# A change to a kernel

A Trainium2 kernel in raw Bass. Each change is traced through the code before it is run; then its result is given, and at the end why.

## The inputs

The reference program's inputs, by name, type and shape:

~~~text
x: float32 [8, 256, 512]
ctx_2048: float32 [8, 256, 512]
L0_xattn_Wh: float32 [4, 128, 128]
L0_xattn_wg_w: float32 [512, 512]
L0_xattn_wo_w: float32 [512, 512]
L0_xattn_gn_gamma: float32 [512]
L0_xattn_gn_beta: float32 [512]
L0_ffn_w1: float32 [1408, 512]
L0_ffn_w2: float32 [512, 1408]
L0_ffn_w3: float32 [1408, 512]
L1_xattn_Wi: float32 [1536, 16]
L1_xattn_bi: float32 [16]
L1_xattn_Wf: float32 [1536, 16]
L1_xattn_bf: float32 [16]
L1_xattn_ln_scale: float32 [512]
L1_ffn_norm_w: float32 [512]
L1_ffn_gate_w: float32 [32, 512]
L1_ffn_w13: float32 [32, 512, 512]
L1_ffn_w2: float32 [32, 256, 512]
L1_ffn_shared_gate_w: float32 [512, 256]
L1_ffn_shared_up_w: float32 [512, 256]
L1_ffn_shared_down_w: float32 [256, 512]
~~~

## The kernel

This version passes the check below. Parts that the changes do not touch are left out, as marked.

~~~python
from contextlib import ExitStack, contextmanager
import numpy as np
import concourse.bass as bass
from concourse import mybir
ALU = mybir.AluOpType
ACT = mybir.ActivationFunctionType
AX = mybir.AxisListType
F32 = mybir.dt.float32
F32R = mybir.dt.float32r
BF16 = mybir.dt.bfloat16
I32 = mybir.dt.int32
U32 = mybir.dt.uint32
ds = bass.ds
P = 128
B, S, D = 8, 256, 512
KD = D // P
CB = S // P
T = B * S
NT = T // P
# ... lines 20 to 33 left out
NE, TOPK, FI = 32, 4, 256
# ... lines 35 to 39 left out
class Steps:
    def __init__(self, eng, sem):
        self.eng, self.sem, self.n, self.base = eng, sem, 0, 0
    def did(self, ins):
        ins.then_inc(self.sem, 1)
        self.n += 1
    def settle(self):
        self.eng.wait_ge(self.sem, self.base + self.n)
# ... lines 48 to 51 left out
    def loop(self, lo, hi, per):
        before = self.n
# ... lines 54 to 58 left out
def shape_constants():
# ... lines 60 to 65 left out
    first = dect[:P].reshape(P, H0 * S)
# ... lines 67 to 69 left out
    ident = np.eye(P, dtype=np.float32)
    future = np.where(r[:, None] <= r[None, :], 0.0, MASKED).astype(np.float32)
    before = (r[:, None] < r[None, :]).astype(np.float32)
# ... lines 73 to 78 left out
def program(nc, a, out, upto=99):
    with ExitStack() as top:
        held = [ExitStack(), []]
        def sem(name):
            held[1].append(held[0].enter_context(nc.semaphore(name)))
            return held[1][-1]
# ... lines 85 to 97 left out
        def psum(st, name, shape, dt=F32):
            return st.enter_context(nc.psum_tensor(name, shape, dt))
        def sbuf(st, name, shape, dt=F32):
            return st.enter_context(nc.sbuf_tensor(name, shape, dt))
        x = sbuf(top, "x_res", [P, NT, D])
        ident = sbuf(top, "ident", [P, P])
        powers = sbuf(top, "powers", [P, 2])
        x_rows = a["x"].rearrange("b (c p) d -> p (b c) d", p=P)
        y_d = [scratch_dram(f"y_d{s}", [T + P + NE, D]) for s in range(2)]
        ctx_rows = a["ctx_2048"].rearrange("b (c p) d -> p (b c) d", p=P)
        with ExitStack() as st:
# ... lines 109 to 111 left out
            with ExitStack() as sr:
                retention(nc, sr, sem, sbuf, psum, a, x, x_rows, ctx_rows, ident, powers, tern, w_mean, raw, upto)
            if upto >= 2:
                bit_ffn(nc, st, sem, sbuf, psum, x, ident, powers, tern, w_mean)
        clear_semaphores()
        if upto >= 3:
            with ExitStack() as st:
                mlstm(nc, st, sem, sbuf, psum, scratch_dram, a, x, ctx_rows, ident, powers, upto)
        if upto >= 4:
            with ExitStack() as st:
                experts(nc, st, sem, sbuf, psum, scratch_dram, y_d, a, x, ident, powers, out)
# ... lines 123 to 130 left out
class Norm:
# ... lines 132 to 149 left out
    def power(self, pool, powers, n, lanes):
        pool.wait_ge(self.var_ready, n)
        self.nc.gpsimd.tensor_tensor(self.rstd[:, 0:lanes], self.ve[:, 0:lanes],
                                     powers[:, 0:1].to_broadcast([P, lanes]), ALU.pow).then_inc(self.rstd_ready, 1)
def retention(nc, st, sem, sbuf, psum, a, x, x_rows, ctx_rows, ident, powers, tern, w_mean, raw, upto):
# ... lines 155 to 165 left out
    def load_raw(eng, j, dst):
        src = a[f"L0_ffn_{names[j]}"].rearrange("(j p) d -> p j d", p=P)
        eng.dma_start(dst[:].rearrange("p (j d) -> p j d", j=src.shape[1]), src).then_inc(raw_in[j], 16)
# ... lines 169 to 171 left out
    def mean(pool, steps, j):
# ... lines 173 to 176 left out
        nc.gpsimd.tensor_tensor(wrec[:, j:j + 1], m, powers[:, 1:2], ALU.pow).then_inc(mean_ready, 1)
# ... lines 178 to 187 left out
    with ExitStack() as sa:
# ... lines 189 to 212 left out
        def _(sp):
            sp.dma_start(x[:, 0:CB, :], x_rows[:, 0:CB, :]).then_inc(x_in[0], 16)
            sp.dma_start(ident[:], a["consts"][:, C_ID:C_ID + P]).then_inc(ident_in, 16)
# ... lines 216 to 230 left out
        def _(pool):
            steps = Steps(pool, pool_step)
            nc.gpsimd.memset(zeros[:], 0.0).then_inc(fill_done, 1)
            nc.gpsimd.memset(powers[:, 0:1], -0.5).then_inc(fill_done, 1)
            nc.gpsimd.memset(powers[:, 1:2], -1.0).then_inc(fill_done, 1)
# ... lines 236 to 306 left out
        def _(pe):
# ... lines 308 to 321 left out
            def turn(dst, src, done):
                for k in range(KD):
                    last = nc.tensor.transpose(dst[:, k * P:(k + 1) * P], src[:, k * P:(k + 1) * P], ident[:])
                last.then_inc(done, 1)
# ... lines 326 to 371 left out
    with ExitStack() as sb_:
# ... lines 373 to 444 left out
        def _(act):
# ... lines 446 to 454 left out
            def rest(lo, hi):
                with act.Fori(lo, hi) as b:
                    act.wait_ge(p_ps, 2 * b)
                    batch(b)
# ... lines 459 to 496 left out
def bit_ffn(nc, st, sem, sbuf, psum, x, ident, powers, tern, w_mean):
# ... lines 498 to 548 left out
    def after(eng, semaphore, value):
        if not isinstance(value, int) or value > 0:
            eng.wait_ge(semaphore, value)
# ... lines 552 to 587 left out
    def _(pe):
# ... lines 589 to 624 left out
        def tile(t, par):
# ... lines 626 to 629 left out
            more = not isinstance(t, int) or t + 1 < NT
# ... lines 631 to 634 left out
            if not first:
                if more:
# ... lines 637 to 642 left out
        tiles(pe.Fori, tile, tile, tile)
# ... lines 644 to 646 left out
    def _(act):
        for n, (pieces, dst) in enumerate(jobs):
            if n % 2:
                act.wait_ge(wt_ps, n + 1)
                nc.scalar.copy(dst, (tab, tbb)[n % 2][:, 0:len(pieces), :]).then_inc(wt_sb[n % 2], 1)
# ... lines 652 to 663 left out
        def copy_x(t, par):
            act.wait_ge(xqt_ps, t + 1)
            nc.scalar.copy(xqt[:, par], tbb[:, 0:KD, :]).then_inc(xqt_sb, 1)
# ... lines 667 to 672 left out
        def copy_h(t):
            act.wait_ge(hta_ps, t + 1)
            nc.scalar.copy(hqt[:, 0:KA, :], tab[:, 0:KA, :]).then_inc(hta_sb, 1)
            act.wait_ge(htb_ps, t + 1)
            nc.scalar.copy(hqt[:, KA:KF, :], tbb[:, 0:KF - KA, :]).then_inc(htb_sb, 1)
        def tile(t, par):
            inner = not isinstance(t, int)
# ... lines 680 to 696 left out
        tiles(act.Fori, tile, tile, tile)
# ... lines 698 to 700 left out
    def _(dve):
        steps = Steps(dve, dve_step)
        nc.vector.tensor_copy(identb[:], ident[:]).then_inc(idb_ready, 1)
# ... lines 704 to 742 left out
        def tile(t, par):
            inner = not isinstance(t, int)
# ... lines 745 to 768 left out
def mlstm(nc, st, sem, sbuf, psum, scratch_dram, a, x, ctx_rows, ident, powers, upto):
# ... lines 770 to 778 left out
    with ExitStack() as sa:
# ... lines 780 to 786 left out
        ring = [psum(sa, f"m_ring{i}", [P, 512]) for i in range(5)]
# ... lines 788 to 795 left out
        def _(sp):
# ... lines 797 to 815 left out
            with sp.Fori(0, B // 2 - 1) as i:
# ... lines 817 to 825 left out
        def _(pool):
            with pool.Fori(0, B) as b:
                norm.power(pool, powers, b + 1, CB)
        @block.vector
        def _(dve):
# ... lines 831 to 834 left out
            def normalise(b):
                norm.stats(steps, [x[:, ds(CB * b + c, 1), :] for c in range(CB)], LN_EPS)
                dve.wait_ge(norm.rstd_ready, b + 1)
                if not isinstance(b, int) or b:
# ... lines 839 to 842 left out
            def copies(b, u, i):
                if not isinstance(i, int) or i:
# ... lines 845 to 861 left out
        def _(act):
            def batch(b, u, i):
                if not isinstance(i, int) or i:
                    act.wait_ge(stored[u], 64 * i)
                for c in range(CB):
                    act.wait_ge(xt_ps, 2 * b + c + 1)
                    nc.scalar.copy(qt[:, u, :, c * P:(c + 1) * P],
# ... lines 869 to 874 left out
            with act.Fori(1, B // 2) as i:
# ... lines 876 to 878 left out
        def _(pe):
            def batch(b, u, i, first=False):
                for c in range(CB):
# ... lines 882 to 884 left out
                    for k in range(KD):
                        last = nc.tensor.transpose(ring[2 * c][:, k * P:(k + 1) * P], xn[:, c, k * P:(k + 1) * P], ident[:])
# ... lines 887 to 891 left out
                    for k in range(KD):
                        last = nc.tensor.transpose(ring[2 * c + 1][:, k * P:(k + 1) * P], cx[:, u, c, k * P:(k + 1) * P], ident[:])
# ... lines 894 to 906 left out
            with pe.Fori(1, B // 2) as i:
                for u in range(2):
                    batch(2 * i + u, u, i)
    with ExitStack() as sg:
        names = ("ig", "fg", "soft", "cum", "g", "m", "negm", "fl", "zero")
        ig, fg, soft, cum, g, m, negm, fl, zero = (sbuf(sg, "d_" + n, [BH, S]) for n in names)
        tg = psum(sg, "d_tg", [P, 512])
# ... lines 914 to 949 left out
        def _(pe):
            for n, (src, ready) in enumerate(((g, g_ready), (fl, fl_ready))):
                pe.wait_ge(ready, 1)
                for c in range(CB):
                    last = nc.tensor.transpose(tg[:, (2 * n + c) * P:(2 * n + c + 1) * P], src[:, c * P:(c + 1) * P], ident[:])
                last.then_inc(t_ps, 1)
    with ExitStack() as sh:
# ... lines 957 to 973 left out
        qk = psum(sh, "h_qk", [P, HG, 512])
        pvb = [psum(sh, f"h_pv{i}", [P, CB, HG + WIDE - 1, W]) for i in range(2)]
        cst_in = sem("h_cst_in")
        ld = [sem(f"h_ld{u}") for u in range(2)]
        (fills, dve_step, g_staged, v_staged, masked, d_ready, qk_ps, c_ready, pv_ps, h_sb, h_read, hc_in, hc_ready,
         sq_ready, var_ready, rs_ready, pool_step, x_added) = (
            sem("h_" + n) for n in ("fills", "dve_step", "g_staged", "v_staged", "masked", "d_ready", "qk_ps",
# ... lines 981 to 984 left out
        OPEN = 2
        HH = HG // 2
        def after(eng, semaphore, value):
            if not isinstance(value, int) or value > 0:
                eng.wait_ge(semaphore, value)
        def batches(eng, first, middle, last):
            first(0, 0, 0)
            with eng(0, B // 2 - 1) as i:
# ... lines 993 to 996 left out
        def _(sp):
# ... lines 998 to 1012 left out
            with sp.Fori(0, B // 2 - 1) as i:
# ... lines 1014 to 1017 left out
        def _(pool):
            steps = Steps(pool, pool_step)
            nc.gpsimd.memset(va[:], 1.0).then_inc(fills, 1)
# ... lines 1021 to 1025 left out
            def finish(b, u):
# ... lines 1027 to 1033 left out
                nc.gpsimd.tensor_tensor(rs[:].rearrange("p c h -> p (c h)"), var[:].rearrange("p c h -> p (c h)"),
                                        powers[:, 0:1].to_broadcast([P, CB * NH]), ALU.pow).then_inc(rs_ready, 1)
# ... lines 1036 to 1039 left out
            for opened in (hc_ready, rs_ready, x_added):
                pool.sem_inc(opened, OPEN)
# ... lines 1042 to 1046 left out
        def _(act):
            def stage_g(b, m, u):
                act.wait_ge(ld[u], LOADS * m + LOADS)
                after(act, c_ready, 2 * NG * (b - 1))
                nc.scalar.copy(gst[:, u], g_t[:, :, ds(b * NH, NH)]).then_inc(g_staged, 1)
            def stage_v(b, u):
                nc.scalar.copy(va[:, u, :, 0:NH, 0:DH], cx[:, u].rearrange("p c (h e) -> p c h e", e=DH)).then_inc(v_staged, 1)
# ... lines 1054 to 1064 left out
            def take(b, k, u):
# ... lines 1066 to 1068 left out
                nc.scalar.copy(hr[:, u, :, HG * k:HG * (k + 1), :], pvb[k % 2][:, :, 0:HG, :]).then_inc(h_sb, 1)
# ... lines 1070 to 1073 left out
            def batch(b, m, u, first=False, final=False):
                for k in range(NG):
                    if k < NG - 1:
                        decays(b, k + 1, u)
                    elif not final:
# ... lines 1079 to 1086 left out
                if not final:
                    stage_v(b + 1, 1 - u)
            act.wait_ge(fills, 1)
# ... lines 1090 to 1092 left out
            batches(act.Fori, lambda *v: batch(*v, first=True), batch, lambda *v: batch(*v, final=True))
# ... lines 1094 to 1096 left out
        def _(pe):
# ... lines 1098 to 1129 left out
            batches(pe.Fori, lambda *v: batch(*v, first=True), batch, batch)
            values(B - 1, NG - 1, 1)
        @block.vector
        def _(dve):
# ... lines 1134 to 1169 left out
            def batch(b, m, u, first=False, final=False):
                for k in range(NG):
# ... lines 1172 to 1174 left out
                    elif not final:
# ... lines 1176 to 1180 left out
            dve.sem_inc(h_read, OPEN)
            dve.sem_inc(var_ready, OPEN)
            mask(0, 0, 0)
            mask(0, 1, 0)
            batches(lambda lo, hi: steps.loop(lo, hi, 12), lambda *v: batch(*v, first=True), batch,
                    lambda *v: batch(*v, final=True))
            divide(B - 1, 1)
            variance(B - 1)
def experts(nc, st, sem, sbuf, psum, scratch_dram, y_d, a, x, ident, powers, out):
    r_d = scratch_dram("r_d", [T, D + NE + 1])
    logits = sbuf(st, "logits", [P, NT, NE])
# ... lines 1192 to 1200 stand in the diff
    w2_in = [sem(f"w2_in{u}") for u in range(2)]
    def load_w13(eng, e, u):
        eng.dma_start(w13[:, u], a["L1_ffn_w13"][ds(e, 1)].rearrange("e (k p) f -> p (e k) f", p=P)).then_inc(w13_in[u], 16)
    def load_w2(eng, e, u):
        eng.dma_start(w2[:, u], a["L1_ffn_w2"][ds(e, 1)].rearrange("e (k p) f -> p (e k) f", p=P)).then_inc(w2_in[u], 16)
    with ExitStack() as sa:
# ... lines 1207 to 1221 left out
        tbank = [psum(sa, f"e_t{c}", [P, 512]) for c in range(CB)]
        lbank = psum(sa, "e_l", [P, 512])
        gbank = psum(sa, "e_g", [P, KI, S])
        ubank = psum(sa, "e_u", [P, KI, S])
        dbank = [psum(sa, f"e_d{c}", [P, D]) for c in range(CB)]
        norm = Norm(nc, sa, sem, sbuf, "ln3", CB)
        (e_in, w_in, gwt_ps, gwt_sb, dve_step, xl_ready, base_ready, ms_ready, me_ready, rr_ready, r_ready, r_free,
         r_ps, rt_sb, l_ps, l_sb, g_ps, u_ps, sil_ready, av_ready, d_ps, added) = (
            sem("e_" + n) for n in ("in", "w_in", "gwt_ps", "gwt_sb", "dve_step", "xl_ready", "base_ready", "ms_ready",
                                    "me_ready", "rr_ready", "r_ready", "r_free", "r_ps", "rt_sb", "l_ps", "l_sb",
                                    "g_ps", "u_ps", "sil_ready", "av_ready", "d_ps", "added"))
        r_out = [sem(f"e_r_out{u}") for u in range(2)]
        OPEN = 2
        block = sa.enter_context(nc.Block())
        @block.sync
        def _(sp):
# ... lines 1238 to 1246 left out
            sp.sem_inc(r_free, OPEN)
            with sp.Fori(0, B // 2) as i:
                for u in range(2):
                    b = 2 * i + u
                    sp.wait_ge(r_ready, b + 1)
                    sp.dma_start(r_d[ds(S * b, S), 0:D].rearrange("(c p) d -> p c d", p=P), r[:, u]).then_inc(r_out[u], 16)
                    sp.wait_ge(r_out[u], 16 * i + 16)
                    sp.sem_inc(r_free, 1)
        @block.gpsimd
        def _(pool):
            pool.sem_inc(base_ready, OPEN)
            with pool.Fori(0, B) as b:
                norm.power(pool, powers, b + 1, CB)
                pool.wait_ge(me_ready, b + 1)
                nc.gpsimd.tensor_tensor(rr[:], me[:], powers[:, 0:1].to_broadcast([P, CB]), ALU.pow).then_inc(rr_ready, 1)
# ... lines 1262 to 1265 left out
        def _(dve):
            steps = Steps(dve, dve_step)
            dve.sem_inc(av_ready, OPEN)
# ... lines 1269 to 1295 left out
            def residual(b):
# ... lines 1297 to 1301 left out
                last.then_inc(added, 1)
            dve.sem_inc(added, 1)
            dve.sem_inc(l_sb, 1)
# ... lines 1305 to 1317 left out
        def _(act):
            def squares(b):
                act.wait_ge(xl_ready, b + 1)
                for c in range(CB):
                    act.wait_ge(ms_ready, CB * b + c) if not (isinstance(b, int) and b == 0 and c == 0) else None
                    nc.scalar.activation(sq[:], xl[:, c, :], ACT.Square, accum_out=ms[:, c:c + 1]).then_inc(ms_ready, 1)
            def turned(b, u):
                act.wait_ge(r_ps, OPEN + b + 1)
                act.wait_ge(u_ps, OPEN + b - 1)
                for c in range(CB):
                    last = nc.scalar.copy(rt[:, u, :, c * P:(c + 1) * P], tbank[c][:].rearrange("p (k n) -> p k n", n=P))
                last.then_inc(rt_sb, 1)
# ... lines 1330 to 1333 left out
            act.sem_inc(sil_ready, OPEN)
            squares(0)
            turned(0, 0)
            squares(1)
            silu(0)
            turned(1, 1)
            with act.Fori(0, B // 2 - 1) as i:
                for u in range(2):
# ... lines 1342 to 1344 left out
                    turned(b + 1, u)
            silu(B - 1)
        @block.tensor
        def _(pe):
            pe.wait_ge(e_in, 32)
            for k in range(KD):
                last = nc.tensor.transpose(lbank[:, k * NE:(k + 1) * NE], gw[:, k * P:(k + 1) * P], ident[0:NE, 0:NE])
            last.then_inc(gwt_ps, 1)
            for opened in (r_ps, d_ps, u_ps):
                pe.sem_inc(opened, OPEN)
            pe.wait_ge(gwt_sb, 1)
            pe.wait_ge(w_in, 48)
            def turn(b, u):
                pe.wait_ge(r_ready, b + 1)
                for c in range(CB):
                    for k in range(KD):
                        last = nc.tensor.transpose(tbank[c][:, k * P:(k + 1) * P], r[:, u, c, k * P:(k + 1) * P], ident[:])
                last.then_inc(r_ps, 1)
# ... lines 1363 to 1377 left out
            def down(b, u):
                pe.wait_ge(av_ready, OPEN + b + 1)
                pe.wait_ge(added, b + 1)
# ... lines 1381 to 1385 left out
            turn(0, 0)
            up(0, 0)
            turn(1, 1)
            with pe.Fori(0, B // 2 - 1) as i:
                for u in range(2):
                    b = 2 * i + 1 + u
                    up(b, 1 - u)
                    turn(b + 1, u)
# ... lines 1394 to 1397 left out
    with ExitStack() as sr:
# ... lines 1399 to 1404 left out
        ef = sbuf(sr, "rt_ef", [P, NT, TOPK])
        ex = sbuf(sr, "rt_ex", [P, NT, NE])
        es = sbuf(sr, "rt_es", [P, NT])
        oh = sbuf(sr, "rt_oh", [P, TOPK, NT, NE])
# ... lines 1409 to 1412 left out
        prod = sbuf(sr, "rt_prod", [P, TOPK, NT, NE])
        pk = sbuf(sr, "rt_pk", [P, NT, TOPK])
        pi = sbuf(sr, "rt_pi", [P, NT, TOPK], I32)
        li = sbuf(sr, "rt_li", [P, NT, TOPK], I32)
        bi = sbuf(sr, "rt_bi", [P, NT, TOPK], I32)
        lo = sbuf(sr, "rt_lo", [P, NT * TOPK])
        hi = sbuf(sr, "rt_hi", [P, NT * TOPK])
        ohlo = sbuf(sr, "rt_ohlo", [P, 2, TOPK, P])
        ohhi = sbuf(sr, "rt_ohhi", [P, 2, TOPK, P])
        rank_bank = psum(sr, "rt_rank", [P, 512])
        cnt_bank = psum(sr, "rt_cnt", [P, 512])
# ... lines 1424 to 1430 stand in the diff
        ends = sbuf(sr, "rt_ends", [P, NE])
        past = sbuf(sr, "rt_past", [P, NE])
# ... lines 1433 to 1435 left out
        first = sbuf(sr, "rt_first", [P, 1])
# ... lines 1437 to 1440 left out
        lost = sbuf(sr, "rt_lost", [P, NT, NE])
# ... lines 1442 to 1451 left out
        empty = sbuf(sr, "rt_empty", [P, P])
        bef, iota, tok = cst[:, 0:P], cst[:, P:2 * P], cst[:, 2 * P:2 * P + NT]
# ... lines 1454 to 1460 stand in the diff
        @block.sync
        def _(sp):
            sp.dma_start(cst[:], a["consts"][:, C_BEF:C_ALL]).then_inc(cst_in, 16)
            sp.dma_start(y_d[0][0:T, :].rearrange("(c p) d -> p c d", p=P), x[:]).then_inc(base_out, 16)
            sp.wait_ge(fills, 3)
            sp.dma_start(y_d[1][0:T, :].rearrange("(p q) d -> p q d", p=P),
                         zero_row[:].unsqueeze(1).to_broadcast([P, NT, D])).then_inc(base_out, 16)
            sp.wait_ge(w_ready, 1)
            sp.dma_start(r_d[:, D:].rearrange("(t p) e -> p t e", p=P), weights[:]).then_inc(base_out, 16)
            for s in range(2):
                sp.dma_start(y_d[s][T + P:, :], zero_row[0:NE, :]).then_inc(base_out, 16)
            sp.wait_ge(base_out, 80)
        @block.gpsimd
        def _(pool):
            nc.gpsimd.memset(onesb[:], 1.0).then_inc(fills, 1)
            nc.gpsimd.memset(zerob[:], 0.0).then_inc(fills, 1)
            nc.gpsimd.memset(zero_row[:], 0.0).then_inc(fills, 1)
        @block.scalar
# ... lines 1479 to 1487 stand in the diff
            pe.wait_ge(fills, 2)
            nc.tensor.matmul(tab[:], zerob[:], zerob[:], start=True, stop=False, skip_group_check=True)
# ... lines 1490 to 1493 left out
            for n in range(4):
                last = nc.tensor.matmul(tile_bank[:, n], utile_w[:, n], ident[:], start=True, stop=True)
# ... lines 1496 to 1506 stand in the diff
                    for k in range(TOPK):
                        last = nc.tensor.matmul(tab[:], ohlo[:, u, k, :], ohhi[:, u, k, :], start=False, stop=False,
# ... lines 1509 to 1511 left out
            nc.tensor.transpose(turn_bank[:], token_of[:], ident[:]).then_inc(turn_ps, 1)
# ... lines 1513 to 1516 left out
        def _(dve):
# ... lines 1518 to 1528 left out
            steps.then(nc.vector.tensor_copy(ef[:], i8[:, :, 0:TOPK]))
            for k in range(TOPK):
# ... lines 1531 to 1544 left out
            dve.sem_inc(w_ready, 1)
# ... lines 1546 to 1553 left out
            steps.then(nc.vector.tensor_scalar(tiles_i[:], tiles_i[:], P.bit_length() - 1, None, ALU.arith_shift_right))
            steps.then(nc.vector.tensor_copy(tiles[:], tiles_i[:]))
            steps.then(nc.vector.tensor_tensor(tiles[:], tiles[:], over[:], ALU.add))
            steps.did(nc.vector.tensor_scalar(unit[:], tok[:, 0:1], float(T), None, ALU.add))
            steps.then(nc.vector.tensor_tensor_scan(ends[:], tiles[:], offs[:, 0, :], 0.0, ALU.add, ALU.add))
            steps.did(nc.vector.tensor_scalar(utile[:], ends[:, NE - 1:NE], -1.0, None, ALU.add))
            steps.did(nc.vector.tensor_tensor(starts[:], ends[:], tiles[:], ALU.subtract))
            steps.then(nc.vector.tensor_scalar(past[:], ends[:], unit[:], None, ALU.is_le))
# ... lines 1562 to 1568 stand in the diff
            steps.did(nc.vector.tensor_scalar(late[:], utile[:], float(RT), None, ALU.is_ge))
            steps.did(nc.vector.tensor_scalar(spare[:], first[:], float(P), None, ALU.add))
            steps.then(nc.vector.tensor_scalar(wcol[:], first[:], -1.0, float(NE), ALU.mult, ALU.add))
# ... lines 1572 to 1581 left out
            dve.sem_inc(mask_ready, 1)
# ... lines 1583 to 1587 left out
            steps.then(nc.vector.tensor_tensor(lost[:], offs[:], weights[:, :, 0:NE], ALU.mult))
            nc.vector.scalar_tensor_tensor(lost[:], lost[:], float(2 ** -20), mask[:], ALU.mult, ALU.mult).then_inc(lost_ready, 1)
            for k in range(TOPK):
                steps.did(nc.vector.tensor_tensor(prod[:, k], oh[:, k], pos[:], ALU.mult))
            steps.settle()
            for k in range(TOPK):
# ... lines 1594 to 1598 left out
            steps.then(nc.vector.tensor_scalar(bi[:], pi[:], P.bit_length() - 1, None, ALU.arith_shift_right))
            steps.did(nc.vector.tensor_copy(lo[:], flat(li)))
            steps.then(nc.vector.tensor_copy(hi[:], flat(bi)))
            with dve.Fori(0, NT // 2) as i:
                for u in range(2):
                    t = 2 * i + u
                    dve.wait_ge(hot_used, t + 1)
                    for k in range(TOPK):
                        c = ds(TOPK * t + k, 1)
# ... lines 1608 to 1614 left out
            steps.did(nc.vector.tensor_scalar(final_row[:], tile_bank[:, 2, :], lead[:], float(T), ALU.mult, ALU.add))
# ... lines 1616 to 1624 left out
            steps.did(nc.vector.tensor_copy(route[:, 0], token_of[:]))
            dve.wait_ge(same_ps, 1)
            steps.then(nc.vector.tensor_copy(route[:, 1], same_bank[:]))
    with ExitStack() as se:
# ... lines 1629 to 1649 stand in the diff
                                    "xt_hi", "xt_lo", "h_ps", "gs_ready", "av_ready", "at_ps", "at_hi", "at_lo",
                                    "eo_ps", "eo_sb"))
# ... lines 1652 to 1703 stand in the diff
                sp.wait_ge(w13_in[u], 16 * i + 16)
                sp.wait_ge(w2_in[u], 16 * i + 16)
                sp.sem_inc(w_ready, 1)
            with sp.Fori(0, NE // 2 - 1) as i:
# ... lines 1708 to 1712 left out
                    sp.wait_ge(w2_lo, e + 1)
                    load_w2(sp, e + 2, u)
            for u in range(2):
# ... lines 1716 to 1725 stand in the diff
                hi, lo = xt[s]
                pe.wait_ge(w13_lo, e + 1)
# ... lines 1728 to 1733 left out
            def turn_act(i, s):
                pe.wait_ge(av_ready, OPEN + 2 * i + s + 1)
                for f in range(KI):
                    last = nc.tensor.transpose(abank[s][:, f * P:(f + 1) * P], av[s][:, f * P:(f + 1) * P], ident[:])
                last.then_inc(at_ps, 1)
            def down(i, s, e, between=None):
# ... lines 1740 to 1743 left out
                pe.wait_ge(eo_sb, OPEN + 2 * i + s - 1)
                for f in range(KI):
                    nc.tensor.matmul(obank[s][:], hi[:, f, :], w2p[0][:, at, f, :], start=f == 0, stop=False)
                    nc.tensor.matmul(obank[s][:], hi[:, f, :], w2p[1][:, at, f, :], start=False, stop=False)
# ... lines 1748 to 1750 left out
                for f in range(KI):
                    last = nc.tensor.matmul(obank[s][:], lo[:, f, :], w2p[0][:, at, f, :], start=False, stop=f == KI - 1)
# ... lines 1753 to 1767 stand in the diff
                    for s in range(2):
                        up(i + 1, s, following[s])
            n = last_of(pe)
            first = experts_of(0)
# ... lines 1772 to 1787 stand in the diff
                act.wait_ge(av_ready, OPEN + 2 * i + s - 1)
                nc.scalar.activation(gs[s][:], hbank[s][:, 0:FI], ACT.Silu).then_inc(gs_ready, 1)
            def turned_act(i, s):
                act.wait_ge(at_ps, OPEN + 2 * i + s + 1)
# ... lines 1792 to 1815 stand in the diff
                return nc.vector.tensor_tensor(dst, src, hi.bitcast(F32), ALU.subtract)
            def turned(i, s):
                dve.wait_ge(xt_hi, 2 * i + s + 1)
                lo_part(xt[s][1][:], xbank[s][:].rearrange("p (k n) -> p k n", n=P), xt[s][0][:]).then_inc(xt_lo, 1)
# ... lines 1820 to 1828 left out
            def at_first_unit(j, code):
                with dve.If(code < (NE - 2) * STRIDE):
                    with dve.If(code % STRIDE == 0):
                        dve.wait_ge(eo_ps, OPEN + j)
                        split(code // STRIDE + 2)
            def gated(i, s):
                dve.wait_ge(gs_ready, 2 * i + s + 1)
                dve.wait_ge(at_ps, OPEN + 2 * i + s - 1)
                nc.vector.scalar_tensor_tensor(av[s][:], gs[s][:], rw[:, s:s + 1], hbank[s][:, FI:2 * FI],
                                               ALU.mult, ALU.mult).then_inc(av_ready, 1)
# ... lines 1839 to 1865 stand in the diff
            sem("c_" + n) for n in ("final_in", "final_ready", "lost_ps", "paired", "summed", "stored"))
        block = sc.enter_context(nc.Block())
        def rows(dram, c):
# ... lines 1869 to 1875 stand in the diff
                sp.wait_ge(summed, c + 1)
                sp.dma_start(rows(out.rearrange("b s d -> (b s) d"), c),
                             parts[:, 0, c * R:(c + 1) * R, :]).then_inc(stored, 16)
# ... lines 1879 to 1885 stand in the diff
        def _(pe):
            pe.wait_ge(final_ready, 1)
            for c in range(CH):
# ... lines 1889 to 1900 stand in the diff
                dve.wait_ge(part_in[c], 32)
                nc.vector.tensor_tensor(mine, mine, other, ALU.add).then_inc(paired, 1)
                dve.wait_ge(paired, c + 1)
                dve.wait_ge(lost_ps, c + 1)
                nc.vector.tensor_tensor(mine, mine, lost_y[c % 2][:], ALU.add).then_inc(summed, 1)
# ... lines 1906 to 1921 left out
~~~

## The check

Each version is built for the chip and then run in the instruction-level simulator with its race detector on. The run must end, and the outputs must be finite and agree with the reference within bounds. A version can fail by a data race, a semaphore race, a deadlock, NaN or inf, wrong values, a read of memory that it has not written, or a refusal by the build. The simulator fills memory that was never written with NaN and refuses most reads of bytes that still belong to an earlier tile. The race detector takes semaphore waits and drains, with what follows from them, as order. Queue order serves between TensorE's matmuls and transposes, except in the row-tile case below; on another engine it does not order a compute instruction's write after an earlier compute instruction's read, whatever the distance. It also counts as data races, when nothing orders them, two engines on one PSUM bank and 32-partition quadrant, reads included; two matmuls from different row tiles of one tiling mode into one bank and quadrant; and two Pool instructions in which different Q7 cores both read or both write the same 16 partitions, the cores being counted from each operand's start partition. A wait on an engine's compute instruction covers its earlier compute instructions. Most reads of SBUF or PSUM bytes last written under another tensor's name are refused, padding included.

## Change 1, to the kernel above

~~~diff
--- before.py
+++ after.py
@@ -1192,9 +1192,8 @@
     route = sbuf(st, "route", [P, 2, ROUTES], I32)
     unit_tile = sbuf(st, "unit_tile", [P, ROUTES], I32)
     unit_col = sbuf(st, "unit_col", [P, ROUTES], I32)
-    lost_t = sbuf(st, "lost_t", [NE, T])
+    lost_t = sbuf(st, "lost_t", [P, NT // 4, P])
     last_round = sbuf(st, "last_round", [P, 1], I32)
-    carry = sbuf(st, "carry", [P, 2])
     w13 = sbuf(st, "w13", [P, 2, KD, 2 * FI])
     w2 = sbuf(st, "w2", [P, 2, KI, D])
     w13_in = [sem(f"w13_in{u}") for u in range(2)]
@@ -1424,7 +1423,7 @@
         tab = psum(sr, "rt_tab", [P, P])
         turn_bank = psum(sr, "rt_turn", [P, P])
         tile_bank = psum(sr, "rt_tile", [P, 4, P])
-        lost_bank = [psum(sr, f"rt_lost{h}", [NE, 4 * P]) for h in range(2)]
+        lost_bank = psum(sr, "rt_lost_bank", [P, NT // 4, P])
         same_bank = psum(sr, "rt_same", [P, P])
         tiles = sbuf(sr, "rt_tiles", [P, NE])
         tiles_i = sbuf(sr, "rt_tiles_i", [P, NE], I32)
@@ -1454,7 +1453,7 @@
         cst_in, dve_step, step2, ex_in, ex_ready, mask_ready, ranked, hot_ready, hot_used, tile_ps = (
             sem("rt_" + n) for n in ("cst_in", "dve_step", "step2", "ex_in", "ex_ready", "mask_ready", "ranked",
                                      "hot_ready", "hot_used", "tile_ps"))
-        lost_ready, lost_ps, lost_sb = (sem("rt_" + n) for n in ("lost_ready", "lost_ps", "lost_sb"))
+        lost_ready, lost_ps = (sem("rt_" + n) for n in ("lost_ready", "lost_ps"))
         fills, base_out, w_ready, turn_ps, token_ready, turned_ready, same_ps = (
             sem("rt_" + n) for n in ("fills", "base_out", "w_ready", "turn_ps", "token_ready", "turned_ready", "same_ps"))
         block = sr.enter_context(nc.Block())
@@ -1479,9 +1478,8 @@
         def _(act):
             act.wait_ge(ex_in, 1)
             nc.scalar.activation(ex[:], ex[:], ACT.Exp).then_inc(ex_ready, 1)
-            for h in range(NT // 4):
-                act.wait_ge(lost_ps, h + 1)
-                nc.scalar.copy(lost_t[:, 4 * h * P:4 * (h + 1) * P], lost_bank[h % 2][:]).then_inc(lost_sb, 1)
+            act.wait_ge(lost_ps, 1)
+            nc.scalar.copy(lost_t[:], lost_bank[:])
         @block.tensor
         def _(pe):
             pe.sem_inc(hot_used, 2)
@@ -1496,11 +1494,8 @@
             last.then_inc(tile_ps, 1)
             pe.wait_ge(lost_ready, 1)
             for h in range(NT // 4):
-                if h >= 2:
-                    pe.wait_ge(lost_sb, h - 1)
-                for t in range(4):
-                    last = nc.tensor.transpose(lost_bank[h % 2][:, t * P:(t + 1) * P], lost[:, 4 * h + t, :], ident[:])
-                last.then_inc(lost_ps, 1)
+                last = nc.tensor.transpose(lost_bank[:, h, :], lost[:, 4 * h:4 * h + 4, :].rearrange("p t e -> p (t e)"), ident[:])
+            last.then_inc(lost_ps, 1)
             with pe.Fori(0, NT // 2) as i:
                 for u in range(2):
                     pe.wait_ge(hot_ready, 2 * i + u + 1)
@@ -1562,7 +1557,7 @@
             steps.did(nc.vector.tensor_copy(last_round[:], utile[:]))
             steps.did(nc.vector.tensor_reduce(first[:], past[:], AX.X, ALU.add))
             steps.then(nc.vector.tensor_tensor(tiles[:], past[:], tiles[:], ALU.mult))
-            steps.did(nc.vector.tensor_scalar(last_round[:], last_round[:], 1, None, ALU.arith_shift_right))
+            steps.did(nc.vector.tensor_scalar(last_round[:], last_round[:], 2, None, ALU.arith_shift_right))
             steps.then(nc.vector.tensor_reduce(utile[:], tiles[:], AX.X, ALU.add))
             steps.did(nc.vector.tensor_scalar(lead[:], unit[:], 0.0, None, ALU.is_equal))
             steps.then(nc.vector.tensor_tensor(utile[:], unit[:], utile[:], ALU.subtract))
@@ -1629,21 +1624,22 @@
         SPLIT = 3
         w13p = [sbuf(se, f"x_w13_{p}", [P, SPLIT, KD, 2 * FI], F32R) for p in ("hi", "lo")]
         w2p = [sbuf(se, f"x_w2_{p}", [P, SPLIT, KI, D], F32R) for p in ("hi", "lo")]
-        ix = sbuf(se, "x_ix", [P, 2], I32)
-        ox = [sbuf(se, f"x_ox{s}", [P, 1], I32) for s in range(2)]
-        xg = [sbuf(se, f"x_g{s}", [P, D + NE + 1]) for s in range(2)]
+        ix = [sbuf(se, f"x_ix{q}", [P, 2], I32) for q in range(2)]
+        ox = [sbuf(se, f"x_ox{q}", [P, 2], I32) for q in range(2)]
+        xg = [[sbuf(se, f"x_g{q}{s}", [P, D + NE + 1]) for s in range(2)] for q in range(2)]
         rw = sbuf(se, "x_rw", [P, 2])
         xt = [[sbuf(se, f"x_t{s}_{p}", [P, KD, P], F32R) for p in ("hi", "lo")] for s in range(2)]
         gs = [sbuf(se, f"x_gs{s}", [P, FI]) for s in range(2)]
         av = [sbuf(se, f"x_av{s}", [P, FI]) for s in range(2)]
         avt = [[sbuf(se, f"x_avt{s}_{p}", [P, KI, P], F32R) for p in ("hi", "lo")] for s in range(2)]
-        eo = [sbuf(se, f"x_eo{s}", [P, D]) for s in range(2)]
+        eo = [[sbuf(se, f"x_eo{q}{s}", [P, D]) for s in range(2)] for q in range(2)]
         xbank = [psum(se, f"x_xb{s}", [P, D]) for s in range(2)]
         hbank = [psum(se, f"x_h{s}", [P, 2 * FI]) for s in range(2)]
         abank = [psum(se, f"x_ab{s}", [P, FI]) for s in range(2)]
         obank = [psum(se, f"x_o{s}", [P, D]) for s in range(2)]
         got = [sem(f"x_got{s}") for s in range(2)]
         added = [sem(f"x_added{s}") for s in range(2)]
+        ticks = sem("x_ticks")
         (fills, ix_ready, ox_ready, rw_ready, w_ready, w13_hi, w13_lo, w2_hi, w2_lo, xt_ps, xt_hi, xt_lo, h_ps, gs_ready, av_ready,
          at_ps, at_hi, at_lo, eo_ps, eo_sb) = (
             sem("x_" + n) for n in ("fills", "ix_ready", "ox_ready", "rw_ready", "w_ready", "w13_hi", "w13_lo", "w2_hi", "w2_lo", "xt_ps",
@@ -1652,52 +1648,54 @@
         OPEN = 2
         block = se.enter_context(nc.Block())
         def last_of(eng):
-            return eng.value_load(last_round[0:1, 0:1], min_val=0, max_val=(T * TOPK // P + NE) // 2 - 1)
+            return eng.value_load(last_round[0:1, 0:1], min_val=0, max_val=(T * TOPK // P + NE) // 4 - 1)
         def code_of(eng, j):
             return eng.value_load(unit_tile[0:1, ds(j, 1)], min_val=0, max_val=NE * STRIDE - 1)
         def column_of(eng, j):
             return eng.value_load(unit_col[0:1, ds(j, 1)], min_val=0, max_val=NE)
         @block.gpsimd
         def _(pool):
-            for s in range(2):
-                nc.gpsimd.memset(xg[s][:], 0.0).then_inc(fills, 1)
-            pool.wait_ge(fills, 2)
-            def gathers(i, first=False):
-                if not first:
-                    pool.wait_ge(rw_ready, 2 * i)
-                nc.gpsimd.tensor_copy(ix[:], route[:, 1, ds(2 * i, 2)]).then_inc(ix_ready, 1)
-                pool.wait_ge(ix_ready, i + 1)
-                nc.gpsimd.tensor_tensor(carry[:, 0:1], powers[:, 0:1], powers[:, 0:1], ALU.mult)
+            for q in range(2):
+                for s in range(2):
+                    nc.gpsimd.memset(xg[q][s][:], 0.0).then_inc(fills, 1)
+            pool.wait_ge(fills, 4)
+            def gathers(r, q):
+                pool.wait_ge(ix_ready, r + 1)
+                if not isinstance(r, int) or r >= 2:
+                    pool.wait_ge(rw_ready, 2 * r - 2)
+                pool.sem_inc(ticks, 1)
                 for s in range(2):
                     nc.gpsimd.indirect_dma_start(
-                        out=xg[s][:], out_offset=None, in_=r_d,
-                        in_offset=bass.IndirectOffsetOnAxis(ap=ix[:, s:s + 1], axis=0),
+                        out=xg[q][s][:], out_offset=None, in_=r_d,
+                        in_offset=bass.IndirectOffsetOnAxis(ap=ix[q][:, s:s + 1], axis=0),
                         bounds_check=T - 1, oob_is_err=False).then_inc(got[s], 16)
-            def scatter(i, s, first=False):
-                if not first:
-                    pool.wait_ge(added[s], 16 * i)
-                j = 2 * i + s
-                nc.gpsimd.tensor_copy(ox[s][:], route[:, 0, ds(j, 1)]).then_inc(ox_ready, 1)
-                pool.wait_ge(ox_ready, j + 1)
-                pool.wait_ge(eo_sb, OPEN + j + 1)
-                nc.gpsimd.tensor_tensor(carry[:, s:s + 1], powers[:, 0:1], powers[:, 0:1], ALU.mult)
+            def scatter(r, q, s):
+                if s == 0:
+                    pool.wait_ge(ox_ready, r + 1)
+                if not isinstance(r, int) or r:
+                    pool.wait_ge(added[s], 16 * r)
+                pool.wait_ge(eo_sb, OPEN + 2 * r + s + 1)
+                pool.sem_inc(ticks, 1)
                 nc.gpsimd.indirect_dma_start(
-                    out=y_d[s], out_offset=bass.IndirectOffsetOnAxis(ap=ox[s][:], axis=0),
-                    in_=eo[s][:], in_offset=None, bounds_check=T + P + NE - 1, compute_op=ALU.add).then_inc(added[s], 16)
-            gathers(0, first=True)
+                    out=y_d[s], out_offset=bass.IndirectOffsetOnAxis(ap=ox[q][:, s:s + 1], axis=0),
+                    in_=eo[q][s][:], in_offset=None, bounds_check=T + P + NE - 1, compute_op=ALU.add).then_inc(added[s], 16)
+            def round_of(r, q, more=True):
+                if more:
+                    gathers(r + 2, q)
+                scatter(r, q, 0)
+                scatter(r, q, 1)
             n = last_of(pool)
-            gathers(1)
-            gathers(2)
-            scatter(0, 0, first=True)
-            scatter(0, 1, first=True)
+            gathers(0, 0)
+            gathers(1, 1)
+            round_of(0, 0)
+            round_of(1, 1)
             with pool.Fori(1, n) as i:
-                gathers(i + 2)
-                scatter(i, 0)
-                scatter(i, 1)
-            scatter(n, 0)
-            scatter(n, 1)
+                round_of(2 * i, 0)
+                round_of(2 * i + 1, 1)
+            round_of(2 * n, 0)
+            round_of(2 * n + 1, 1, more=False)
             for s in range(2):
-                pool.wait_ge(added[s], 16 * n + 16)
+                pool.wait_ge(added[s], 32 * n + 32)
         @block.sync
         def _(sp):
             def arrived(i, u):
@@ -1716,10 +1714,10 @@
                 arrived(NE // 2 - 1, u)
         @block.tensor
         def _(pe):
-            def turn(i, s):
+            def turn(i, q, s):
                 pe.wait_ge(got[s], 16 * i + 16)
                 for k in range(KD):
-                    last = nc.tensor.transpose(xbank[s][:, k * P:(k + 1) * P], xg[s][:, k * P:(k + 1) * P], ident[:])
+                    last = nc.tensor.transpose(xbank[s][:, k * P:(k + 1) * P], xg[q][s][:, k * P:(k + 1) * P], ident[:])
                 last.then_inc(xt_ps, 1)
             def up(i, s, e):
                 at = ds(e % SPLIT, 1)
@@ -1753,15 +1751,16 @@
                 last.then_inc(eo_ps, 1)
             for opened in (xt_ps, at_ps, eo_ps):
                 pe.sem_inc(opened, OPEN)
-            pe.wait_ge(fills, 2)
-            turn(0, 0)
-            turn(0, 1)
+            pe.wait_ge(fills, 4)
+            turn(0, 0, 0)
+            turn(0, 0, 1)
             def experts_of(i):
                 return [code_of(pe, 2 * i + s) // STRIDE for s in range(2)]
-            def rest(i, e, following=None):
+            def rest(i, q, e, following=None):
                 turn_act(i, 0)
-                turn(i + 1, 0)
-                turn(i + 1, 1)
+                if following:
+                    turn(i + 1, 1 - q, 0)
+                    turn(i + 1, 1 - q, 1)
                 down(i, 0, e[0], between=lambda: turn_act(i, 1))
                 down(i, 1, e[1])
                 if following:
@@ -1772,16 +1771,18 @@
             for s in range(2):
                 up(0, s, first[s])
             with pe.Fori(0, n) as i:
-                rest(i, experts_of(i), experts_of(i + 1))
-            rest(n, experts_of(n))
+                for q in range(2):
+                    rest(2 * i + q, q, experts_of(2 * i + q), experts_of(2 * i + q + 1))
+            rest(2 * n, 0, experts_of(2 * n), experts_of(2 * n + 1))
+            rest(2 * n + 1, 1, experts_of(2 * n + 1))
         @block.scalar
         def _(act):
-            def turned(i, s, first=False):
+            def turned(i, q, s, first=False):
                 j = 2 * i + s
                 act.wait_ge(xt_ps, OPEN + j + 1)
                 if not first:
                     act.wait_ge(av_ready, OPEN + j - 1)
-                nc.scalar.copy(rw[:, s:s + 1], xg[s][:, ds(D + column_of(act, j), 1)]).then_inc(rw_ready, 1)
+                nc.scalar.copy(rw[:, s:s + 1], xg[q][s][:, ds(D + column_of(act, j), 1)]).then_inc(rw_ready, 1)
                 nc.scalar.copy(xt[s][0][:], xbank[s][:].rearrange("p (k n) -> p k n", n=P)).then_inc(xt_hi, 1)
             def silu(i, s):
                 act.wait_ge(h_ps, 2 * i + s + 1)
@@ -1792,24 +1793,31 @@
                 act.wait_ge(eo_ps, OPEN + 2 * i + s - 1)
                 nc.scalar.copy(avt[s][0][:], abank[s][:].rearrange("p (f n) -> p f n", n=P)).then_inc(at_hi, 1)
             act.sem_inc(eo_sb, OPEN)
-            turned(0, 0, first=True)
-            turned(0, 1, first=True)
-            def round_of(i, first=False):
+            turned(0, 0, 0, first=True)
+            turned(0, 0, 1, first=True)
+            def round_of(i, q, more=True, before=None):
                 silu(i, 0)
                 silu(i, 1)
                 turned_act(i, 0)
-                turned(i + 1, 0)
-                turned(i + 1, 1)
+                if more:
+                    turned(i + 1, 1 - q, 0)
+                    turned(i + 1, 1 - q, 1)
                 turned_act(i, 1)
                 for s in range(2):
                     act.wait_ge(eo_ps, OPEN + 2 * i + s + 1)
-                    if not first:
-                        act.wait_ge(added[s], 16 * i)
-                    nc.scalar.copy(eo[s][:], obank[s][:]).then_inc(eo_sb, 1)
+                    if before is not None:
+                        act.wait_ge(added[s], 16 * before)
+                    nc.scalar.copy(eo[q][s][:], obank[s][:]).then_inc(eo_sb, 1)
             n = last_of(act)
-            round_of(0, first=True)
-            with act.Fori(1, n + 1) as i:
-                round_of(i)
+            round_of(0, 0)
+            round_of(1, 1)
+            with act.Fori(0, n - 1) as i:
+                round_of(2 * i + 2, 0, before=2 * i + 1)
+                round_of(2 * i + 3, 1, before=2 * i + 2)
+            for s in range(2):
+                act.wait_ge(added[s], 32 * n)
+            round_of(2 * n, 0)
+            round_of(2 * n + 1, 1, more=False)
         @block.vector
         def _(dve):
             def lo_part(dst, src, hi):
@@ -1839,27 +1847,51 @@
             def turned_act(i, s):
                 dve.wait_ge(at_hi, 2 * i + s + 1)
                 lo_part(avt[s][1][:], abank[s][:].rearrange("p (f n) -> p f n", n=P), avt[s][0][:]).then_inc(at_lo, 1)
+            def gather_rows(r, q):
+                nc.vector.tensor_copy(ix[q][:], route[:, 1, ds(2 * r, 2)]).then_inc(ix_ready, 1)
+            def scatter_rows(r, q, before):
+                if before is not None:
+                    for s in range(2):
+                        dve.wait_ge(added[s], 16 * before)
+                nc.vector.tensor_copy(ox[q][:], route[:, 0, ds(2 * r, 2)]).then_inc(ox_ready, 1)
+            def round_of(r, q, more=True, before=None):
+                codes_next = [code_of(dve, 2 * r + 1), code_of(dve, 2 * r + 2)]
+                if more:
+                    gather_rows(r + 2, q)
+                gated(r, 0)
+                turned_act(r, 0)
+                gated(r, 1)
+                if more:
+                    turned(r + 1, 0)
+                turned_act(r, 1)
+                if more:
+                    turned(r + 1, 1)
+                scatter_rows(r, q, before)
+                for s in range(2 if more else 0):
+                    at_first_unit(2 * r + 1 + s, codes_next[s])
+            gather_rows(0, 0)
+            gather_rows(1, 1)
             dve.sem_inc(av_ready, OPEN)
             split(0)
             turned(0, 0)
             turned(0, 1)
             split(1)
             at_first_unit(0, code_of(dve, 0))
-            with dve.Fori(0, last_of(dve) + 1) as i:
-                codes_next = [code_of(dve, 2 * i + 1), code_of(dve, 2 * i + 2)]
-                gated(i, 0)
-                turned_act(i, 0)
-                gated(i, 1)
-                turned(i + 1, 0)
-                turned_act(i, 1)
-                turned(i + 1, 1)
-                for s in range(2):
-                    at_first_unit(2 * i + 1 + s, codes_next[s])
+            n = last_of(dve)
+            round_of(0, 0)
+            round_of(1, 1)
+            with dve.Fori(0, n - 1) as i:
+                round_of(2 * i + 2, 0, before=2 * i + 1)
+                round_of(2 * i + 3, 1, before=2 * i + 2)
+            for s in range(2):
+                dve.wait_ge(added[s], 32 * n)
+            round_of(2 * n, 0)
+            round_of(2 * n + 1, 1, more=False)
     with ExitStack() as sc:
         CH = 4
         R = NT // CH
         parts = sbuf(sc, "c_parts", [P, 2, NT, D])
-        final = sbuf(sc, "c_final", [NE, 2, D])
+        final = sbuf(sc, "c_final", [P, 2, D])
         lost_y = [psum(sc, f"c_lost{h}", [P, R, D]) for h in range(2)]
         part_in = [sem(f"c_part_in{c}") for c in range(CH)]
         final_in, final_ready, lost_ps, paired, summed, stored = (
@@ -1869,7 +1901,8 @@
             return dram[0:T, :].rearrange("(t p) d -> p t d", p=P)[:, c * R:(c + 1) * R, :]
         @block.sync
         def _(sp):
-            sp.dma_start(final[:, 0], y_d[0][T + P:, :]).then_inc(final_in, 16)
+            for g in range(R):
+                sp.dma_start(final[g * NE:(g + 1) * NE, 0], y_d[0][T + P:, :]).then_inc(final_in, 16)
             for c in range(CH):
                 sp.dma_start(parts[:, 0, c * R:(c + 1) * R, :], rows(y_d[0], c)).then_inc(part_in[c], 16)
             for c in range(CH):
@@ -1879,7 +1912,8 @@
             sp.wait_ge(stored, 16 * CH)
         @block.scalar
         def _(act):
-            act.dma_start(final[:, 1], y_d[1][T + P:, :]).then_inc(final_in, 16)
+            for g in range(R):
+                act.dma_start(final[g * NE:(g + 1) * NE, 1], y_d[1][T + P:, :]).then_inc(final_in, 16)
             for c in range(CH):
                 act.dma_start(parts[:, 1, c * R:(c + 1) * R, :], rows(y_d[1], c)).then_inc(part_in[c], 16)
         @block.tensor
@@ -1889,12 +1923,12 @@
                 if c >= 2:
                     pe.wait_ge(summed, c - 1)
                 for t in range(R):
-                    last = nc.tensor.matmul(lost_y[c % 2][:, t, :], lost_t[:, (c * R + t) * P:(c * R + t + 1) * P],
-                                            final[:, 0, :], start=True, stop=True)
+                    last = nc.tensor.matmul(lost_y[c % 2][:, t, :], lost_t[t * NE:(t + 1) * NE, c, :],
+                                            final[t * NE:(t + 1) * NE, 0, :], start=True, stop=True)
                 last.then_inc(lost_ps, 1)
         @block.vector
         def _(dve):
-            dve.wait_ge(final_in, 32)
+            dve.wait_ge(final_in, 32 * R)
             nc.vector.tensor_tensor(final[:, 0], final[:, 0], final[:, 1], ALU.add).then_inc(final_ready, 1)
             for c in range(CH):
                 mine, other = (parts[:, h, c * R:(c + 1) * R, :] for h in range(2))
~~~

### Trace

1. The hunks, in order.
- `lost_t` becomes `[P, NT // 4, P]`; `carry` goes.
- `lost_bank` becomes one tile `[P, 4, P]`; `lost_sb` goes.
- ACT makes one copy of it, and PE makes four wide transposes.
- `last_round` shifts by 2 instead of 1.
- In the expert stage `ix`, `ox`, `xg`, `eo` are doubled over q; `got[s]` and `added[s]` stay per s; `ticks` is new.
- The bound of `last_of` becomes `// 4 - 1`.
- The Pool program is rewritten with `sem_inc(ticks, 1)` where `carry` operations stood; DVE now writes `ix` and `ox`.
- PE, ACT and DVE loops are unrolled by two rounds, with tails 2n and 2n+1.
- In the last stage `final` is `[P, 2, D]`, filled by four copies per half, and the matmuls take 32-partition slices.

2. Lost path. T = 2048, NT = 16. `lost[:, 4h:4h+4, :]` flattened is [128, 128], so row t*32+e of `lost_bank[:, h, :]` is expert e of token tile 4h+t. The bank holds 4*128*4 = 2048 bytes, exactly one. The reader takes `lost_t[t * NE:(t + 1) * NE, c, :]` for tile c*4+t, with R = 4, which agrees. ACT waits `lost_ps` 1, and the increment stands on the last transpose. The removed `lost_sb` wait guarded bank reuse, which no longer happens.

3. Do the final matmuls collide across row tiles? Slices at partitions 0, 32, 64, 96 are four row tiles. Output `lost_y[c % 2][:, t, :]` is 512 fp32, one bank for each t. Bank t of either half is always written from row tile t, and reuse at c = 2 waits `summed` 1. `final` gets 8 DMAs, 128 increments, and DVE waits `32 * R` = 128, the full total, so partial counts do no harm there. Both operands start on the same partition.

4. Round counts. Units U number at least 32, one per expert, so n = (U-1)>>2 is at least 7. Rounds run 0..2n+1, units 0..4n+3, which covers U-1. ACT and DVE: rounds 0, 1, then `Fori(0, n - 1)` gives 2..2n-1, then 2n, 2n+1. Pool: 0, 1, `Fori(1, n)` gives 2..2n-1, then the tail. PE: 0..2n-1, then the tail. All agree. How routes of units past U are formed stands in left-out lines; with the bound n = 23 the highest code read is 4n+4 = 96, the same index as 2n+2 with the old bound 47.

5. `ix` reuse. `gather_rows(r + 2, q)` overwrites `ix[q]`, read by gather r. DVE has by then passed `turned(r, 1)`, which waits `xt_hi`, after `xt_ps`, after PE's wait on `got[s]`. This holds only if that `got` wait really means that gather r has landed, so the `got` counting decides.

6. `got` counting, first trips. Pool runs `gathers(0, 0)`: waits `ix_ready` 1, then issues two gathers, `.then_inc(got[s], 16)`. Then `gathers(1, 1)`: waits `ix_ready` 2, and the condition `if not isinstance(r, int) or r >= 2` is false, so no `rw_ready` wait. It issues two more gathers, again on `got[0]` and `got[1]`. DVE gives `ix_ready` 1 and 2 at its very start, independent of any gather. So gather 0 and gather 1 into `xg[0][0]` and `xg[1][0]` are in flight together, both raising `got[0]`.
PE waits `pe.wait_ge(got[s], 16 * i + 16)`, that is 16 for `turn(0, 0, 0)`. Sixteen increments can be made up of some from gather 0 and some from gather 1.

7. Could being on one Pool queue close this? The Trainium skill's DMA page says that the 16 engines finish independently, that only the completion semaphore orders DMAs, and that two DMAs in flight on one semaphore let the wait pass before the first has landed; it asks for one semaphore per in-flight slot. The `ticks` increment is never waited on and is no order on a DMA. So nothing closes it.

8. Middle trip. At round r, `gathers(r + 2, q)` waits `rw_ready` 2r+2, which shows round r consumed, while gather r+1 on the same `got[s]` may be in flight. PE's next wait, 16(r+1)+16, can be met by a mix of gathers r+1 and r+2. The old code issued gather i only after `rw_ready` 2i, following PE's wait for gather i-1, so each semaphore had one in flight. The overlap is new and recurs every round.

9. The scatters. `scatter(r, q, s)` waits `added[s]` 16r first, so one is in flight per semaphore. ACT waits `16 * before` with before = r-1, enough for `eo[q]` last used by r-2; the tail waits 32n, also enough. DVE's waits for `ox[q]` are the same. These close.

10. The tail gather. Pool's `round_of(2 * n, 0)` has more=True, so it issues gather 2n+2. DVE supplies its `ix`, but PE's last `turn` is for 2n+1 and waits 16(2n+2). No `wait_ge` on `got` asks for gather 2n+2. Does it hit the next stage's memory? `x_w13` and `x_w2` take 48 + 24 = 72 KiB before `x_g00`; `c_parts` and `final` take 64 + 4 = 68 KiB, so with the same base there is no overlap.

11. Deadlock. Scatter r needs `ox_ready` r+1, for which DVE needs `turned(r + 1, 1)`, gather r+1, issued in round r-1. Then `added` 32n needs the scatters of round 2n-1, whose `eo_sb` ACT gives before its own wait. No cycle.

12. Weighing. Layouts, loop counts and scatter waits hold. What fails is the wait on `got[s]`, which increments of two unordered DMAs can meet from the first round. It is present on every schedule and comes first, at PE's `turn(0, 0, 0)`. A data race on `xg` is the consequence, but the ambiguous wait itself is what would be reported. Forecast: a semaphore race on `x_got`.

Verdict before the run: it fails with a semaphore race (chance of passing: 10 in 100).

### Result

The version failed with a semaphore race.

~~~text
SemaphoreRace: PE (I-5829) waits for semaphore $158 x_got0 >= 16, which can be met by Pool (I-5557) (incremented it to 16) and also by Pool (I-5565) (incremented it to 32): on hardware the wait may pass after either.
~~~

## Trying a fix

Steps 6 and 8 found it: Pool I-5557 and I-5565 both raise `x_got0`, and PE I-5829 cannot tell which made 16. A repair is one semaphore per slot, counted per parity, which keeps both gathers in flight. Step 10's unread gather goes too.

~~~diff
--- before.py
+++ after.py
@@ -1638,5 +1638,5 @@
         abank = [psum(se, f"x_ab{s}", [P, FI]) for s in range(2)]
         obank = [psum(se, f"x_o{s}", [P, D]) for s in range(2)]
-        got = [sem(f"x_got{s}") for s in range(2)]
+        got = [[sem(f"x_got{q}{s}") for s in range(2)] for q in range(2)]
         added = [sem(f"x_added{s}") for s in range(2)]
         ticks = sem("x_ticks")
@@ -1669,5 +1669,5 @@
                         out=xg[q][s][:], out_offset=None, in_=r_d,
                         in_offset=bass.IndirectOffsetOnAxis(ap=ix[q][:, s:s + 1], axis=0),
-                        bounds_check=T - 1, oob_is_err=False).then_inc(got[s], 16)
+                        bounds_check=T - 1, oob_is_err=False).then_inc(got[q][s], 16)
             def scatter(r, q, s):
                 if s == 0:
@@ -1693,5 +1693,5 @@
                 round_of(2 * i, 0)
                 round_of(2 * i + 1, 1)
-            round_of(2 * n, 0)
+            round_of(2 * n, 0, more=False)
             round_of(2 * n + 1, 1, more=False)
             for s in range(2):
@@ -1716,5 +1716,5 @@
         def _(pe):
             def turn(i, q, s):
-                pe.wait_ge(got[s], 16 * i + 16)
+                pe.wait_ge(got[q][s], 8 * i + 16 - 8 * q)
                 for k in range(KD):
                     last = nc.tensor.transpose(xbank[s][:, k * P:(k + 1) * P], xg[q][s][:, k * P:(k + 1) * P], ident[:])
~~~

Round i of parity q is gather (i - q) / 2 of its slot, so PE waits for 8i + 16 - 8q. Gather r + 2 follows `rw_ready` 2r + 2, hence PE's wait for gather r, so no wait can mix two. Dropping gather 2n + 2 leaves one unread index write on DVE. Two more semaphores are needed, and a left-out use of `got` or a fault hidden behind the first remains possible. Chance of passing: 82 in 100.

The patched version passed the check.

The pass agrees with the cause: each `got[q][s]` now has at most one gather in flight, a cure that keeps both gathers of a side in flight. The split is not the only repair: letting gather r wait for `rw_ready` 2r, as the kernel did, would also order the increments, without that overlap (not tried). The patched version was not run on a chip. Removing gather 2n+2 was not tested alone. With split semaphores, its increments would go to `got[0][s]` after PE's last wait there. DVE still writes its index row, which nothing reads, so that call could go too.

## Why change 1 failed

The rule is in the Trainium skill's "DMA: Bandwidth & Descriptors": a DMA's 16 increments come from engines that finish independently, so two DMAs in flight on one semaphore can fill a wait before the first has landed. Before the change `pool.wait_ge(rw_ready, 2 * i)` held each gather back until PE had waited for the one before. A chip could therefore transpose stale rows of `xg[0][0]` (not run).

The trace in hindsight. The forecast was right. Step 6 decided it, with step 7 ruling out queue order and `ticks` as a cure. Recounting holds for `rw_ready` 2r+2 in step 8, the bound n = 23 and index 96 in step 4, and 128 for `final_in`.

Step 10 is right that no `wait_ge` on `got` asks for the last gather, 2n+2. In the failing version that gather waits for `ix_ready` and `rw_ready` 4n+2. The patched version does not issue that gather.

Its pass also agrees with steps 2, 3, 9 and 11 on the lost path, row tiles, scatters and deadlock, as far as the check goes. How routes past U are formed rests on left-out lines, as step 4 says.

To carry over. When DMA buffers are doubled so that a second DMA can be issued before the first has been waited for, check that each buffer in flight has its own completion semaphore, or that a wait on a shared one asks for the full count of all the DMAs that may be in flight on it, as `final_in` does.
